# A change to a kernel

A Trainium2 kernel in raw Bass. Each change is traced through the code before it is run; then its result is given, and at the end why.

## The inputs

From the reference program:

~~~python
kernel_name = 'mk_seq_preln_d1_jaxref_r8_be3f04'
_drawn_inputs = setup_inputs
def setup_inputs(seed: int=0):
    np.random.seed(seed)
    _w = jnp.asarray
    def _L0_attn_setup():
        import jax, jax.numpy as jnp
        import numpy as np
        D_INNER, DT_RANK, D_STATE = (256, 64, 16)
        B_SZ, L = (2, 128)
        key = jax.random.key(seed)
        ks = jax.random.split(key, 4)
        x = jax.random.normal(ks[0], (B_SZ, L, D_INNER), dtype=jnp.float32)
        W_xproj = jax.random.normal(ks[1], (DT_RANK + 2 * D_STATE, D_INNER), dtype=jnp.float32) * (1.0 / np.sqrt(D_INNER))
        W_dt = jax.random.normal(ks[2], (D_INNER, DT_RANK), dtype=jnp.float32) * (1.0 / np.sqrt(DT_RANK))
        b_dt = jax.random.normal(ks[3], (D_INNER,), dtype=jnp.float32) * 0.01
        A_log = jnp.log(jnp.broadcast_to(jnp.arange(1, D_STATE + 1, dtype=jnp.float32), (D_INNER, D_STATE)))
        D = jnp.ones((D_INNER,), dtype=jnp.float32)
        return {'x': x, 'W_xproj': W_xproj, 'W_dt': W_dt, 'b_dt': b_dt, 'A_log': A_log, 'D': D}
    _L0_attn_in = _L0_attn_setup()
    def _L0_ffn_setup():
        import jax, jax.numpy as jnp
        import numpy as np
        B, S, D_IN, D_OUT, E = (4, 128, 256, 256, 32)
        MASK_DENSITY = 0.3
        THRESH = 0.5
        key = jax.random.key(seed)
        k_x, k_w, k_m, k_r = jax.random.split(key, 4)
        x = jax.random.normal(k_x, (B, S, D_IN), dtype=jnp.float32)
        bound = np.sqrt(1.0 / D_IN) * np.sqrt(3.0)
        weight = jax.random.uniform(k_w, (D_OUT, D_IN), minval=-bound, maxval=bound, dtype=jnp.float32)
        scale = jnp.ones((D_OUT,), dtype=jnp.float32)
        expert_masks = (jax.random.uniform(k_m, (E, D_OUT, D_IN)) < MASK_DENSITY).astype(jnp.float32)
        router_w = 0.01 * jax.random.normal(k_r, (E, D_IN), dtype=jnp.float32)
        return {'x': x, 'weight': weight, 'scale': scale, 'expert_masks': expert_masks, 'router_w': router_w}
    _L0_ffn_in = _L0_ffn_setup()
    _d = {'L0_attn_x': _L0_attn_in['x'], 'L0_attn_W_xproj': _L0_attn_in['W_xproj'], 'L0_attn_W_dt': _L0_attn_in['W_dt'], 'L0_attn_b_dt': _L0_attn_in['b_dt'], 'L0_attn_A_log': _L0_attn_in['A_log'], 'L0_attn_D': _L0_attn_in['D'], 'L0_ffn_weight': _L0_ffn_in['weight'], 'L0_ffn_scale': _L0_ffn_in['scale'], 'L0_ffn_expert_masks': _L0_ffn_in['expert_masks'], 'L0_ffn_router_w': _L0_ffn_in['router_w']}
    _x0 = _d['L0_attn_x']
    _d['L0_attn_x'] = jax.random.normal(jax.random.fold_in(jax.random.key(seed), 1), (2, 1024, 256), dtype=_x0.dtype)
    del _x0
    return _d
def setup_inputs(seed=0):
    import zlib
    import numpy as np
    out = dict(_drawn_inputs(seed))
    spreads = {'L0_attn_D': (1.0, 0.2), 'L0_ffn_scale': (1.0, 0.2)}
    factors = {'L0_attn_b_dt': 8.0}
    for name, (base, spread) in spreads.items():
        noise = np.random.default_rng([zlib.crc32(name.encode()), seed]).standard_normal(out[name].shape)
        drawn = base * np.exp(spread * noise) if base else spread * noise
        out[name] = jnp.asarray(drawn.astype(out[name].dtype))
    for name, factor in factors.items():
        out[name] = (out[name] * factor).astype(out[name].dtype)
    return out
~~~

## The kernel

This version passes the check below. Parts that the changes do not touch are left out, as marked.

~~~python
import concourse.bass as bass
from concourse import mybir
from contextlib import ExitStack
P = 128
B, L, D = 2, 1024, 256
R, N = 64, 16
E = 32
T = B * L
TB = T // P
LB = L // P
DH = D // P
HC = 512
LH = L // HC
M = 64
TILES = 64
SLOTS = TILES * M
BLOCKS = SLOTS // P
QUADS = TILES // 4
LOADS = QUADS // 2
ROW = 2 * D + 2
RING = 4
POOL_STATES = (2, 5, 8, 11, 14)
GROUPS = B * DH
TURNS = GROUPS * N
MASK_FROM = N + 4
SPAN = 2 * D + 2 - D
SKIP = 2 * T
EPS = 1e-5
C_ID, C_TRI, C_ONE, C_RE, C_TILE, C_GO, C_TOK, C_END = 0, 128, 256, 384, 416, 480, 992, 1008
def selective_scan_then_routed_ternary_ffn(nc, x, w_xproj, w_dt, b_dt, a_log, d_skip,
                                           weight, scale, masks, router_w, consts, out):
    fp32, fp16, bf16 = mybir.dt.float32, mybir.dt.float16, mybir.dt.bfloat16
    i32 = mybir.dt.int32
    ALU, ACT, AX = mybir.AluOpType, mybir.ActivationFunctionType, mybir.AxisListType
    xs = nc.dram_tensor("sorted_tokens", (SLOTS, ROW), fp32, kind="Internal").ap()
    bc_rows = nc.dram_tensor("bc_rows", (B, 2 * N, L), fp32, kind="Internal").ap()
    ctx = ExitStack()
    with ctx:
        def sb(name, shape, dt=fp32):
            return ctx.enter_context(nc.sbuf_tensor(name, shape, dt))
        def sem(name):
            return ctx.enter_context(nc.semaphore(name))
        cst = sb("cst", [P, C_END])
        ident = cst[:, C_ID:C_ID + P]
        ident16 = sb("ident16", [P, P], fp16)
# ... lines 46 to 52 left out
        rows = sb("rows", [P, TB, ROW])
# ... lines 54 to 63 left out
        scale_bc = sb("scale_bc", [P, D])
# ... lines 65 to 84 left out
        xs_sb = sb("xs_sb", [P, 4, 4, ROW])
# ... lines 86 to 92 left out
        wT = sb("wT", [P, E, DH, D], fp16)
        flat = "p a l -> p (a l)"
        before = prod[:, :, :].rearrange(flat)
# ... lines 96 to 104 left out
        after = dA[:, :, :].rearrange(flat)
# ... lines 106 to 108 left out
        xsT = xn[:, :, :].rearrange("p t d -> p (t d)")[:, 0:2 * 2 * 4 * 3 * M // 2].bitcast(fp16).rearrange(
            "p (j b q t) -> p j b q t", j=2, b=2, q=4)
        xsT_tiles = xsT.rearrange("p j b q (s t) -> p j (b q) s t", t=M)
        y_sb = cb[:, 0:2, :].rearrange("p j (q t d) -> p (j q) t d", t=2, d=D)
# ... lines 113 to 124 left out
        no_token = sb("no_token", [P, 8])
        to_token = sb("to_token", [P, 8], i32)
        zero = wT[:, E - 4:E, :, :].rearrange("p e h o -> p (e h o)").bitcast(fp32)[:, 0:ROW]
        bank = ctx.enter_context(nc.psum_tensor("bank", [P, 8, HC], fp32))
# ... lines 129 to 191 left out
        s_wm = sem("expert_weights_ready")
        s_wmp = sem("expert_weights_ready_from_gpsimd")
# ... lines 194 to 204 left out
        s_diffs = sem("scaled_diff_ready")
        s_tcol = sem("tile_experts_in_a_column")
        s_trow = sem("tile_experts_in_a_row")
        s_ex = sem("exp_ready")
        s_oh = sem("onehot_ready")
        s_inblk = sem("ranks_in_expert_ready")
        s_rank = sem("ranks_ready")
        s_pos = sem("positions_ready")
        s_te = sem("tile_experts_ready")
        s_scat = sem("scattered")
        s_xs = [sem(f"sorted_loaded{j}") for j in range(4)]
        s_xs0 = sem("first_quad_loaded")
        s_tps = sem("quad_transposed")
        s_tsb = sem("quad_evacuated")
        s_mm = sem("quad_multiplied")
        s_none = sem("no_token_found")
        s_to = sem("to_token_ready")
        s_ysb = sem("tiles_scaled")
        s_fin = sem("block_finished")
        s_out = [sem(f"quad_sent{f}") for f in range(4)]
        s_pad = sem("padding_zeroed")
        s_topw = sem("softmax_weights_ready")
        x_v = x.rearrange("b (t p) d -> p b t d", p=P)
        out_v = out.rearrange("b l d -> (b l) d")
        EARLY, LATE = 3, 4
        lanes = slice(R, 96)
        PROMPT = 2
        LAG = 3
        POOLED = TB - 4
        Q4 = TB // 4
        x1_bank = (2, 3, 4, 5, 5, 2, 3, 0)
        logit_bank = (6, 7)
        upto_bank, rank_bank, te_bank = 6, 4, 5
        sign_ps = bank[:, 1, :]
        diff, cand = ([bank[:, logit_bank[half], n * LB * E:(n + 1) * LB * E].rearrange("p (t e) -> p t e", e=E)
                       for half in range(B)] for n in range(2))
        where = bank[:, rank_bank, :].rearrange("p (t e) -> p t e", e=E)
        cnt, ntile = (bank[:, logit_bank[1], LB * E + n * E:LB * E + (n + 1) * E].bitcast(i32) for n in range(2))
        pos_f = bank[:, logit_bank[1], LB * E + 2 * E:LB * E + 2 * E + TB]
        pool_turns = [k for k in range(TURNS) if k % N in POOL_STATES]
        of_pool = [sum(1 for p in pool_turns if p < k) for k in range(TURNS + 1)]
        of_dve = [k - of_pool[k] for k in range(TURNS + 1)]
        masks_done = MASK_FROM + E
        def b_buffer(k):
            half = of_pool[k] % 2
            if k < masks_done:
                return yT[:, 1, half, :]
            return mask_sb[:, 2 * half:2 * half + 2, :, :].rearrange("p j h i -> p (j h i)")
        ROUTER_AT, CENTRE_AT, SIGNS_AT = MASK_FROM, MASK_FROM + 2, MASK_FROM + 4
        LOGITS_AT = {2 * N + 8 + t: t for t in range(LB)}
        HALF_LOGITS_AT = {3 * N + 8 + t: t for t in range(LB)}
        SOFT_AT = {1: 2, 4: 3, 11: 4, 13: 5, 15: 6, 17: 7}
        DELTA_AT = {2: 2, 5: 3, 12: 4, 14: 5, 16: 6, 18: 7}
        COPY_AT = {k + 1: m for k, m in DELTA_AT.items()}
        PROJECT_AT = {7: 0, 9: 1}
        HIGH_AT = {8: 0, 10: 1}
        MIDDLE_AT = {11: 0, 13: 1}
# ... lines 262 to 264 left out
        def _(sp):
            for q in range(4):
                sp.dma_start(x_sb[:, 4 * q:4 * q + 4, :], x_v[:, q // 2, 4 * (q % 2):4 * (q % 2) + 4, :]).then_inc(s_x[q], 16)
            sp.dma_start(w_nat[:, :, :], weight.rearrange("(h p) i -> p h i", p=P)).then_inc(s_late, 16)
            sp.dma_start(rw_nat[:, :], router_w).then_inc(s_late, 16)
            sp.dma_start(dsk[:, :], d_skip.rearrange("(h p) -> p h", p=P),
                         allow_slow_non_contiguous=True).then_inc(s_late, 16)
            sp.dma_start(scale_bc[:, :], scale.partition_broadcast(P)).then_inc(s_late, 16)
            def write_bc(b):
                sp.wait_ge(s_low, LH * (b + 1))
                sp.dma_start(bc_rows[b, :, :], xd[lanes, :]).then_inc(s_dump, 16)
            def load_c(k):
                b, n = k // (DH * N), k % N
                if k >= RING:
                    sp.wait_ge(s_prod, k - RING + 1)
                if k % (DH * N) == 0:
                    sp.wait_ge(s_dump, 16 * (b + 1))
                sp.dma_start(cb[:, k % RING, :], bc_rows[b, N + n, :].partition_broadcast(P)).then_inc(s_c[k % RING], 16)
            def load_b(i):
                k = pool_turns[i]
                b, n = k // (DH * N), k % N
                if i >= 2:
                    sp.wait_ge(s_scan, pool_turns[i - 2] + 1)
                if k >= masks_done:
                    sp.wait_ge(s_mps, E - 2 + 2 * (i % 2))
                sp.dma_start(b_buffer(k), bc_rows[b, n, :].partition_broadcast(P)).then_inc(s_bload[i % 2], 16)
            def write_zeros(blk):
                sp.dma_start(xs[blk * P:(blk + 1) * P, :], zero).then_inc(s_zeroed, 16)
            write_bc(0)
            load_c(0)
            load_c(1)
            if pool_turns:
                sp.wait_ge(s_xnps, 2 * DH * LH)
                load_b(0)
            load_c(2)
            load_c(3)
            if pool_turns:
                load_b(1)
            sp.wait_ge(s_zero, 1)
            for k in range(TURNS):
                for i in range(2, len(pool_turns)):
                    if k == max(pool_turns[i - 2], masks_done - 2 + 2 * (i % 2) if pool_turns[i] >= masks_done else 0):
                        load_b(i)
                if k + RING < TURNS - 1:
                    load_c(k + RING)
                if k < N:
                    write_zeros(2 * k)
                    write_zeros(2 * k + 1)
                if k == N - 4:
                    write_bc(1)
            xs_v = xs.rearrange("(g t p) c -> g p t c", t=4, p=P)
            sp.wait_ge(s_scat, 16 * TB)
            for g in range(LOADS):
                if g >= 4:
                    sp.wait_ge(s_tps, 2 * g - 6)
                    sp.wait_ge(s_fin, 4 * g - 12)
                if g == 0:
                    sp.dma_start(xs_sb[:, 0, 0:2, :], xs_v[0, :, 0:2, :]).then_inc(s_xs0, 16)
                    sp.dma_start(xs_sb[:, 0, 2:4, :], xs_v[0, :, 2:4, :]).then_inc(s_xs[0], 16)
                else:
                    sp.dma_start(xs_sb[:, g % 4, :, :], xs_v[g]).then_inc(s_xs[g % 4], 16)
        @block.gpsimd
        def _(pool):
            pool.memset(zero, 0.0).then_inc(s_zero, 1)
            pool.wait_ge(s_late, 16 * LATE)
            pool.wait_ge(s_cst, 16)
            pool.tensor_scalar(w_neg[:, :, :], w_nat[:, :, :], -0.25, None, ALU.is_lt).then_inc(s_sign, 1)
            pool.tensor_scalar(w_pos[:, :, :], w_nat[:, :, :], 0.25, None, ALU.is_gt).then_inc(s_sign, 1)
            pool.wait_ge(s_sign, 2)
            pool.tensor_tensor(w_nat[:, :, :], w_pos[:, :, :], w_neg[:, :, :], ALU.subtract).then_inc(s_wq, 1)
            for dh in range(DH):
                pool.tensor_scalar(diag_d[:, dh, :], ident, dsk[:, dh:dh + 1], None, ALU.mult).then_inc(s_diag, 1)
            pool.wait_ge(s_rstd, 2)
            for t in range(POOLED, TB):
                pool.tensor_scalar(xn[:, t, :], x_sb[:, t, :], mv[:, t, 0:1], rstd[:, t:t + 1],
                                   ALU.subtract, ALU.mult).then_inc(s_xnpool, 1)
            def bx(k):
                i, b, dh = of_pool[k], k // (DH * N), k // N % DH
                pool.wait_ge(s_bload[i % 2], 16 * (i // 2 + 1))
                pool.wait_ge(s_u, 2 if k < N else 4 if k < 2 * N else 8)
                pool.tensor_tensor(b_buffer(k), b_buffer(k), u[:, dh, b * L:(b + 1) * L], ALU.mult).then_inc(s_gbx, 1)
            def product(k):
                j = k % RING
                pool.wait_ge(s_c[j], 16 * (k // RING + 1))
                pool.wait_ge(s_scan, k + 1)
                if k >= RING:
                    pool.wait_ge(s_sum, k - 3)
                pool.tensor_tensor(prod[:, j, :], h[:, j, :], cb[:, j, :], ALU.mult).then_inc(s_prod, 1)
            def bc_subtract_high(c):
                pool.wait_ge(s_bchi, c + 1)
                pool.tensor_tensor(bc_rest[lanes, c, :], xd[lanes, c * HC:(c + 1) * HC], bc3[lanes, L + c * HC:L + (c + 1) * HC],
                                   ALU.subtract).then_inc(s_rest, 1)
                pool.wait_ge(s_rest, c + 1)
            def bc_subtract_middle(c):
                pool.wait_ge(s_bcmid, c + 1)
                pool.tensor_tensor(bc_low[lanes, c, :], bc_rest[lanes, c, :], bc_mid[lanes, c, :], ALU.subtract).then_inc(s_bclow, 1)
                pool.wait_ge(s_bclow, c + 1)
# ... lines 362 to 375 left out
            pool.tensor_tensor(mine, mine, wqT[:, :, :].rearrange("p h o -> p (h o)").unsqueeze(1).to_broadcast([P, 8, DH * D]),
                               ALU.mult).then_inc(s_wmp, 1)
            for q in range(Q4 // 2):
                pool.wait_ge(s_hi, q + 1)
# ... lines 380 to 382 left out
            pool.wait_ge(s_zeroed, 16 * BLOCKS)
            for t in range(TB):
                if t == 0 or t == PROMPT:
                    pool.wait_ge(s_pos, 1 if t == 0 else 2)
                if t % LB == 0:
                    pool.wait_ge(s_topw, t // LB + 1)
                if t >= LB and t % 4 == 0:
                    pool.wait_ge(s_lov, t // 4 - Q4 // 2 + 1)
                pool.indirect_dma_start(xs, bass.IndirectOffsetOnAxis(ap=pos[:, t:t + 1], axis=0),
                                        rows[:, t, :], None).then_inc(s_scat, 16)
            pool.memset(xsT_tiles[:, :, :, 1, :].rearrange("p j a t -> p (j a) t"), 0.0).then_inc(s_pad, 1)
            for q in range(QUADS):
                f = q % 4
                for blk in range(2):
                    pool.wait_ge(s_fin, q * 2 + (blk + 1))
                    pool.indirect_dma_start(out_v, bass.IndirectOffsetOnAxis(ap=to_token[:, 2 * f + blk:2 * f + blk + 1], axis=0),
                                            y_sb[:, f, blk, :], None, bounds_check=T - 1, oob_is_err=False).then_inc(s_out[f], 16)
            for f in range(4):
                pool.wait_ge(s_out[f], 32 * (QUADS // 4))
        @block.scalar
        def _(act):
# ... lines 404 to 406 left out
            act.dma_start(bdt[:, :], b_dt.rearrange("(h p) -> p h", p=P),
                          allow_slow_non_contiguous=True).then_inc(s_early, 16)
            act.dma_start(alog[:, :, :], a_log.rearrange("(h p) n -> p h n", p=P)).then_inc(s_alog, 16)
            act.preload_act_table_set("natural_log_exp_and_others")
            def rstd_guess(n, blocks):
                act.wait_ge(s_ve, n)
                act.activation(lnv[:, blocks], ve[:, blocks], ACT.Ln).then_inc(s_lnv, 1)
                act.wait_ge(s_lnv, n)
                act.activation(r0[:, blocks], lnv[:, blocks], ACT.Exp, scale=-0.5).then_inc(s_r0, 1)
            def xnT_out(b, q, src):
                act.wait_ge(s_xnps, DH * LH * b + q + 1)
                dh, c = q % DH, q // DH
                act.activation(xnT[:, dh, b * L + c * HC:b * L + (c + 1) * HC], src, ACT.Copy).then_inc(s_xnsb, 1)
            def low_out(b, c, src):
                act.wait_ge(s_xd, LH * b + c + 1)
                if b:
                    act.wait_ge(s_z, DH * LH)
                    act.wait_ge(s_bc3, LH)
                    act.wait_ge(s_dump, 16)
                act.activation(xd[:, c * HC:(c + 1) * HC], src[0:96, :], ACT.Copy).then_inc(s_low, 1)
            def soft_part(m, src):
                dh = m // 2 % DH
                bias = bdt[:, dh:dh + 1]
# ... lines 430 to 434 left out
                act.activation(zb[:, m % 4, :], src, ACT.Identity, bias=bias)
                act.activation(soft[:, m % 4, :], src, ACT.Abs, bias=bias).then_inc(s_abs, 1)
                act.wait_ge(s_abs, m + 1)
                act.activation(soft[:, m % 4, :], soft[:, m % 4, :], ACT.Exp, scale=-1.0).then_inc(s_exp, 1)
                act.wait_ge(s_exp, m + 1)
                act.activation(soft[:, m % 4, :] if m < 2 else delta_ps, soft[:, m % 4, :], ACT.Ln, bias=1.0).then_inc(s_soft, 1)
            def delta_out(m):
                dh, c = m // 2 % DH, m % 2
                cols = slice(m // 4 * L + c * HC, m // 4 * L + (c + 1) * HC)
                act.wait_ge(s_u, m + 1)
                act.activation(delta[:, dh, cols], delta_ps, ACT.Copy).then_inc(s_dsb, 1)
            def bc_move(c, part):
                src = (bc_mid, bc_low)[part]
                act.activation(bc3[32 * part:32 * part + 32, L + c * HC:L + (c + 1) * HC], src[lanes, c, :],
                               ACT.Copy).then_inc(s_bc3, 1)
            rstd_guess(1, slice(0, LB))
            wd_ps, wx_ps = bank[0:R, 6, 0:D], bank[:, 6, D:D + DH * 96]
# ... lines 452 to 465 left out
            def load_mask(e):
                act.dma_start(mask_sb[:, e % 4, :, :], masks[e:e + 1, :, :].rearrange("e (h p) i -> p (e h) i", p=P)
                              ).then_inc(s_mask[e % 4], 16)
            def mask_out(e):
                act.wait_ge(s_mps, e + 1)
                if e + 4 < E:
                    load_mask(e + 4)
                if e == E - 4:
                    act.wait_ge(s_zeroed, 16 * BLOCKS)
                act.activation(wT[:, e, :, :].rearrange("p h o -> p (h o)"), mask_ps, ACT.Copy).then_inc(s_wt, 1)
            def decay(k):
                b, dh, n = k // (DH * N), k // N % DH, k % N
                if k in pool_turns:
                    to = b_ps[k % 2]
                    if k >= 2:
                        act.wait_ge(s_scan, k - 1)
                else:
                    to = dA[:, k % RING, :]
                    if k >= RING:
                        act.wait_ge(s_scan, k - 3)
                act.activation(to, delta[:, dh, b * L:(b + 1) * L], ACT.Exp, scale=a_neg[:, dh, n:n + 1]).then_inc(s_da, 1)
            def y_out(g, c=None):
                act.wait_ge(s_sum, N * (g + 1) if c is None else TURNS + c)
                cols = slice(0, L) if c is None else slice(c * HC, (c + 1) * HC)
                act.activation(yT[:, g // DH, g % DH, cols], yacc[:, cols], ACT.Copy).then_inc(s_yT, 1)
# ... lines 491 to 531 left out
            act.activation(tri_bf[:, :], cst[:, C_TRI:C_TRI + P], ACT.Copy).then_inc(s_cast, 1)
            act.activation(ones_bf[:, :], cst[:, C_ONE:C_ONE + P], ACT.Copy).then_inc(s_cast, 1)
            def x1_out(r):
                act.wait_ge(s_yps, r + 1)
                act.activation(x1[:, 2 * r:2 * r + 2, :], bank[:, x1_bank[r], :].rearrange("p (t d) -> p t d", d=D),
                               ACT.Copy).then_inc(s_x1, 1)
            def apply(t):
                act.activation(xn[:, t, :], x1[:, t, :], ACT.Identity, scale=rstd[:, t:t + 1],
                               bias=shift[:, t:t + 1]).then_inc(s_xn2, 1)
            def high_part(q):
                act.activation(high_low[:, 4 * q:4 * q + 4, 0:D], xn[:, 4 * q:4 * q + 4, :], ACT.Copy).then_inc(s_hi, 1)
            def exp_of(half):
                t = slice(half * LB, (half + 1) * LB)
                act.wait_ge(s_diffs, half + 1)
                act.activation(ex[:, t, :], ex[:, t, :], ACT.Exp).then_inc(s_ex, 1)
# ... lines 547 to 579 left out
            act.wait_ge(s_xn2v, 4)
            high_part(3)
            def quad_out(q, j, head=False):
                act.wait_ge(s_tps, q + 1)
                if not head:
                    act.wait_ge(s_mm, q - 1)
                act.activation(xsT_tiles[:, j, :, 0::2, :], bank[:, j, :].bitcast(fp16).rearrange("p (a s t) -> p a s t", s=2, t=M),
                               ACT.Copy).then_inc(s_tsb, 1)
            act.wait_ge(s_pad, 1)
            quad_out(0, 0, head=True)
            quad_out(1, 1, head=True)
            with act.Fori(1, QUADS // 2) as i:
                for j in range(2):
                    quad_out(i * 2 + j, j)
        @block.vector
        def _(dve):
            step = [0]
            def then_next(ins):
                step[0] += 1
                ins.then_inc(s_dve, 1)
                dve.wait_ge(s_dve, step[0])
            def norm_stats(blocks, src=x_sb, between=None):
                for t in range(blocks.start, blocks.stop):
                    if x_wait and t % 4 == 0:
                        dve.wait_ge(s_x[t // 4], 16)
                    last = dve.bn_stats(st[:, t, :], src[:, t, :])
# ... lines 606 to 610 left out
                then_next(last)
                dve.tensor_scalar(ve[:, blocks], mv[:, blocks, 1], EPS, None, ALU.add).then_inc(s_ve, 1)
                if between is not None:
                    between(1)
            def norm_apply(n, blocks, done, src=x_sb, apply=None):
                dve.wait_ge(s_r0, n)
                then_next(dve.tensor_tensor(rr[:, blocks], r0[:, blocks], r0[:, blocks], ALU.mult))
                then_next(dve.tensor_tensor(rt[:, blocks], rr[:, blocks], ve[:, blocks], ALU.mult))
                then_next(dve.tensor_scalar(rr[:, blocks], rt[:, blocks], -0.5, 1.5, ALU.mult, ALU.add))
                dve.tensor_tensor(rstd[:, blocks], rr[:, blocks], r0[:, blocks], ALU.mult).then_inc(s_rstd, 1)
                dve.wait_ge(s_rstd, n)
                for t in range(blocks.start, blocks.stop if apply is None else apply):
                    dve.tensor_scalar(xn[:, t, :], src[:, t, :], mv[:, t, 0:1], rstd[:, t:t + 1],
                                      ALU.subtract, ALU.mult).then_inc(done, 1)
            def bc_parts():
                half = [slice(c * HC, (c + 1) * HC) for c in range(LH)]
# ... lines 627 to 631 left out
                for n, one in enumerate(steps):
                    for c in range(LH):
                        if n:
                            dve.wait_ge(s_dve, step[0] - 1)
                        else:
                            dve.wait_ge(s_low, c + 1)
                        one(c).then_inc(s_dve, 1)
                        step[0] += 1
                for c in range(LH):
                    dve.wait_ge(s_dve, step[0] - 1 + c)
                    dve.tensor_copy(bc3[32:64, half[c]], bc_low[lanes, c, :]).then_inc(s_bc3, 1)
            def bc_high(c):
                dve.wait_ge(s_low, LH + c + 1)
                dve.tensor_copy(bc3[lanes, L + c * HC:L + (c + 1) * HC], xd[lanes, c * HC:(c + 1) * HC]).then_inc(s_bchi, 1)
            def bc_middle(c):
                dve.wait_ge(s_rest, c + 1)
                dve.tensor_copy(bc_mid[lanes, c, :], bc_rest[lanes, c, :]).then_inc(s_bcmid, 1)
            def delta_u(m):
                b, dh, c = m // 4, m // 2 % DH, m % 2
                cols = slice(b * L + c * HC, b * L + (c + 1) * HC)
                dve.wait_ge(s_soft, m + 1)
                to = delta[:, dh, cols] if m < 2 else delta_ps
                dve.scalar_tensor_tensor(to, zb[:, m % 4, :], 0.0, soft[:, m % 4, :] if m < 2 else to, ALU.max, ALU.add).then_inc(s_delta, 1)
                dve.wait_ge(s_delta, m + 1)
                dve.tensor_tensor(u[:, dh, cols], to, xnT[:, dh, cols], ALU.mult).then_inc(s_u, 1)
# ... lines 657 to 717 left out
            def rstd_and_shift(half):
                blocks = slice(half * LB, half * LB + LB)
                dve.wait_ge(s_r0, half + 3)
                then_next(dve.tensor_tensor(rr[:, blocks], r0[:, blocks], r0[:, blocks], ALU.mult))
                then_next(dve.tensor_tensor(rt[:, blocks], rr[:, blocks], ve[:, blocks], ALU.mult))
                then_next(dve.tensor_scalar(rr[:, blocks], rt[:, blocks], -0.5, 1.5, ALU.mult, ALU.add))
                dve.tensor_tensor(rstd[:, blocks], rr[:, blocks], r0[:, blocks], ALU.mult).then_inc(s_rstd, 1)
                dve.wait_ge(s_rstd, half + 3)
                dve.scalar_tensor_tensor(shift[:, blocks], mv[:, blocks, 0], -1.0, rstd[:, blocks],
                                         ALU.mult, ALU.mult).then_inc(s_shift, 1)
            from_end = cst[:, C_RE:C_RE + E].unsqueeze(1).to_broadcast([P, LB, E])
            def largest(half):
                t = slice(half * LB, (half + 1) * LB)
                dve.wait_ge(s_logit, half + 1)
                then_next(dve.tensor_reduce(mx[:, t], diff[half], AX.X, ALU.max))
                dve.tensor_tensor(diff[half], diff[half], mx[:, t].unsqueeze(2).to_broadcast([P, LB, E]), ALU.subtract).then_inc(s_diff, 1)
            def one_hot(half):
                t = slice(half * LB, (half + 1) * LB)
                dve.wait_ge(s_diff, half + 1)
                then_next(dve.scalar_tensor_tensor(cand[half], diff[half], 0.0, from_end, ALU.is_equal, ALU.mult))
                then_next(dve.tensor_reduce(first[:, t], cand[half], AX.X, ALU.max))
                dve.tensor_tensor(oh[:, t, :], cand[half], first[:, t].unsqueeze(2).to_broadcast([P, LB, E]), ALU.is_equal).then_inc(s_oh, 1)
            def scaled(half):
                t = slice(half * LB, (half + 1) * LB)
                dve.tensor_tensor(ex[:, t, :], diff[half], rstd[:, t].unsqueeze(2).to_broadcast([P, LB, E]),
                                  ALU.mult).then_inc(s_diffs, 1)
            def weights(half):
                t = slice(half * LB, (half + 1) * LB)
                dve.wait_ge(s_ex, half + 1)
                then_next(dve.tensor_reduce(se[:, t], ex[:, t, :], AX.X, ALU.add))
                dve.reciprocal(top_w[:, t], se[:, t])
                dve.tensor_copy(token[:, t], cst[:, C_TOK + half * LB:C_TOK + (half + 1) * LB]).then_inc(s_topw, 1)
# ... lines 750 to 784 left out
            then_next(dve.tensor_scalar(past, incl[0:TILES, :], cst[0:TILES, C_TOK:C_TOK + 1], None, ALU.is_lt))
            dve.tensor_reduce(te_f, past, AX.X, ALU.add).then_inc(s_tcol, 1)
            dve.wait_ge(s_trow, 1)
            dve.tensor_scalar(te[:, :], bank[0:1, te_bank, 0:TILES], float(E - 1), None, ALU.min).then_inc(s_te, 1)
            dve.wait_ge(s_wt, E)
            dve.wait_ge(s_w2, 4)
            dve.wait_ge(s_wps, 5)
            for e in range(0, E - 8, 8):
                eight = wT[:, e:e + 8, :, :].rearrange("p e h o -> p e (h o)")
                dve.tensor_tensor(eight, eight, sign_ps.unsqueeze(1).to_broadcast([P, 8, DH * D]), ALU.mult).then_inc(s_wm, 1)
            def finish(q, s, times, sent=None):
                f, rows_of = s % 4, xs_sb[:, s // 2, 2 * (s % 2):2 * (s % 2) + 2, :]
                here = slice(2 * f, 2 * f + 2)
                dve.wait_ge(s_xs0 if s == 0 and sent is None else s_xs[s // 2], times)
                if sent is not None:
                    dve.wait_ge(s_out[f], sent)
                dve.tensor_scalar(no_token[:, here], rows_of[:, :, SPAN - 1], 0.0, float(SKIP), ALU.is_equal, ALU.mult).then_inc(s_none, 1)
                dve.wait_ge(s_mm, q + 1)
                dve.tensor_tensor(y_sb[:, f, :, :], bank[:, 2 + f, :].rearrange("p (t d) -> p t d", t=2),
                                  scale_bc[:, :].unsqueeze(1).to_broadcast([P, 2, D]), ALU.mult).then_inc(s_ysb, 1)
                dve.wait_ge(s_none, q + 1)
                dve.scalar_tensor_tensor(to_token[:, here], no_token[:, here], -1.0, rows_of[:, :, SPAN - 1],
                                         ALU.add, ALU.add).then_inc(s_to, 1)
                dve.wait_ge(s_ysb, q + 1)
                dve.wait_ge(s_to, q + 1)
                for blk in range(2):
                    dve.scalar_tensor_tensor(y_sb[:, f, blk, :], y_sb[:, f, blk, :], rows_of[:, blk, SPAN - 2:SPAN - 1],
                                             rows_of[:, blk, SPAN:SPAN + D], ALU.mult, ALU.add).then_inc(s_fin, 1)
            for s in range(8):
                finish(s, s, 16, sent=32 if s >= 4 else None)
            with dve.Fori(1, QUADS // 8) as i:
                for s in range(8):
                    finish(i * 8 + s, s, i * 16 + 16, sent=i * 64 + 32 * (s // 4))
        @block.tensor
        def _(pe):
            wd_ps, wx_ps = bank[0:R, 6, 0:D], bank[:, 6, D:D + DH * 96]
            pe.wait_ge(s_cst, 16)
            pe.wait_ge(s_early, 16 * EARLY)
# ... lines 823 to 826 left out
            mm.then_inc(s_wps, 1)
            def turn_xn(b, q, dst):
                dh, c = q % DH, q // DH
                for t in range(4):
                    blk = b * LB + 4 * c + t
                    if blk < POOLED:
                        pe.wait_ge(s_xn, blk + 1)
                    else:
                        pe.wait_ge(s_xnpool, blk - POOLED + 1)
                    mm = pe.transpose(dst[:, t * P:(t + 1) * P], xn[:, blk, dh * P:(dh + 1) * P], ident)
                mm.then_inc(s_xnps, 1)
            def project(b, c, dst):
                cols = slice(b * L + c * HC, b * L + (c + 1) * HC)
                pe.wait_ge(s_xnsb, DH * LH * b + DH * (c + 1))
                for dh in range(DH):
                    mm = pe.matmul(dst[0:96, :], wxT[:, dh, :], xnT[:, dh, cols], start=(dh == 0), stop=(dh == DH - 1))
                mm.then_inc(s_xd, 1)
            def delta_in(m, dst):
                b, dh, c = m // 4, m // 2 % DH, m % 2
                pe.wait_ge(s_low, LH * b + c + 1)
                pe.matmul(dst, wdT[:, dh * P:(dh + 1) * P], xd[0:R, c * HC:(c + 1) * HC], start=True, stop=True).then_inc(s_z, 1)
            for q in range(DH * LH):
                turn_xn(0, q, bank[:, q, :])
# ... lines 850 to 855 left out
            def prepare(k):
                if k in SOFT_AT:
                    m = SOFT_AT[k]
                    pe.wait_ge(s_abs, m)
                    pe.wait_ge(s_low, LH if m < 4 else B * LH)
                    delta_in(m, w_ps)
                if k in PROJECT_AT:
                    c = PROJECT_AT[k]
                    pe.wait_ge(s_abs, 4)
                    pe.wait_ge(s_low, LH + c)
                    project(1, c, w_ps)
# ... lines 867 to 869 left out
            def b_rows(k):
                b, n = k // (DH * N), k % N
                if k >= 2:
                    pe.wait_ge(s_scan, k - 1)
                for c in range(LH):
                    cols = slice(b * L + c * HC, b * L + (c + 1) * HC)
                    mm = pe.matmul(b_ps[k % 2][:, c * HC:(c + 1) * HC], pick[:, n:n + 1].to_broadcast([96, P]),
                                   bc3[:, cols], start=True, stop=True)
                mm.then_inc(s_bready, 1)
            def turn_signs(dst):
                for ic in range(DH):
                    for oc in range(DH):
                        mm = pe.transpose(dst[:, ic * D + oc * P:ic * D + (oc + 1) * P],
                                          w_nat[:, oc, ic * P:(ic + 1) * P], ident)
                mm.then_inc(s_wps, 1)
            def turn_mask(e, j, times):
                pe.wait_ge(s_mask[j], times)
                pe.wait_ge(s_wt, e)
                for ic in range(DH):
                    for oc in range(DH):
                        mm = pe.transpose(mask_ps[:, ic * D + oc * P:ic * D + (oc + 1) * P],
                                          mask_upper[:, j, oc, ic * P:(ic + 1) * P], ident_bf[:, :])
                mm.then_inc(s_mps, 1)
            def skip_and_residual(g, t):
                b, dh = g // DH, g % DH
                cols = yacc[:, t * P:(t + 1) * P]
                pe.matmul(cols, diag_d[:, dh, :], xnT[:, dh, b * L + t * P:b * L + (t + 1) * P],
                          start=False, stop=False, skip_group_check=True)
                pe.matmul(cols, x_sb[:, b * LB + t, dh * P:(dh + 1) * P], ident,
                          start=False, stop=False, skip_group_check=True)
            def sums(k, j, first=False, last=False, apart=False):
                if k < TURNS - 1:
                    pe.wait_ge(s_prod, k + 1)
                for c in range(LH):
                    if k == TURNS - 1:
                        pe.wait_ge(s_last, c + 1)
                    mm = pe.matmul(yacc[:, c * HC:(c + 1) * HC], ident, prod[:, j, c * HC:(c + 1) * HC],
                                   start=first, stop=last, skip_group_check=True)
                    if apart and c == 0:
                        mm.then_inc(s_sum, 1)
                mm.then_inc(s_sum, 1)
# ... lines 911 to 919 left out
            def logits(half, t, dh, first):
                return pe.matmul(bank[:, logit_bank[half], t * E:(t + 1) * E], yT[:, half, dh, t * P:(t + 1) * P],
                                 rw_mid[:, dh, :], start=first, stop=(dh == DH - 1), skip_group_check=True)
            def last_c_row():
                k = TURNS - 1
                pe.wait_ge(s_scan, k)
                for c in range(LH):
                    cols = slice(L + c * HC, L + (c + 1) * HC)
                    mm = pe.matmul(b_ps[(k + 1) % 2][:, c * HC:(c + 1) * HC], pick[:, N + k % N:N + k % N + 1].to_broadcast([96, P]),
                                   bc3[:, cols], start=True, stop=True)
                mm.then_inc(s_crow, 1)
# ... lines 931 to 977 left out
            def turn_x1(r):
                for t in range(2):
                    for dh in range(DH):
                        blk = 2 * r + t
                        mm = pe.transpose(bank[:, x1_bank[r], t * D + dh * P:t * D + (dh + 1) * P],
                                          yT[:, blk // LB, dh, (blk % LB) * P:(blk % LB + 1) * P], ident)
                mm.then_inc(s_yps, 1)
# ... lines 985 to 999 left out
            for r in range(4, 8):
                turn_x1(r)
            def keep_clock(n, dst):
                for _ in range(n):
                    pe.matmul(dst, ident16[:, :], wqT[:, :, :].rearrange("p h o -> p (h o)"), start=True, stop=True)
            pe.wait_ge(s_oh, 2)
            pe.wait_ge(s_cast, 3)
            oh_f = oh[:, :, :].rearrange("p t e -> p (t e)")
            pe.matmul(bank[:, upto_bank, :].rearrange("p (e t) -> p e t", e=E), ones_bf[:, :], oh[:, :, :].rearrange("p t e -> p e t"),
                      start=True, stop=True)
            pe.matmul(bank[:, rank_bank, :], tri_bf[:, :], oh_f, start=True, stop=True).then_inc(s_rank, 1)
            turn_signs(sign_ps)
            pe.wait_ge(s_x1, 8)
            pe.wait_ge(s_tcol, 1)
            pe.matmul(bank[0:1, te_bank, 0:TILES], te_f, ident[0:TILES, 0:TILES], start=True, stop=True).then_inc(s_trow, 1)
            pe.wait_ge(s_te, 1)
            pe.wait_ge(s_scat, 16 * TB)
            keep_clock(8, bank[:, 5, :])
            pe.wait_ge(s_wm, E // 8 - 1)
            pe.wait_ge(s_wmp, 1)
            def turn(q, s, times, head=False):
                j = s % 2
                pe.wait_ge(s_xs0 if s == 0 and head else s_xs[s // 2], times)
                if not head:
                    pe.wait_ge(s_tsb, q - 1)
                tps = bank[:, j, :].bitcast(fp16)
                parts = xs_sb[:, s // 2, 2 * (s % 2):2 * (s % 2) + 2, 0:D].bitcast(fp16)
                for blk in range(2):
                    for part in range(4):
                        at = (4 * blk + part) * P
                        mm = pe.transpose(tps[:, at:at + P], parts[:, blk, part * P:(part + 1) * P], ident16[:, :])
                mm.then_inc(s_tps, 1)
            def experts_of(q):
                _, experts = nc.values_load_multi_w_load_instructions(
                    te[0:1, bass.ds(q * 4, 4)], engines=[mybir.EngineType.PE], min_val=0, max_val=E - 1,
                    skip_runtime_bounds_check_because="VectorE takes the minimum with E - 1, and a count is not negative")
                return experts
            def multiply(q, f, experts, head=False):
                pe.wait_ge(s_tsb, q + 1)
                if not head:
                    pe.wait_ge(s_ysb, q - 3)
                for tile in range(4):
                    blk, odd = tile // 2, tile % 2
                    for part in range(4):
                        mm = pe.matmul(bank[:, 2 + f, blk * D:(blk + 1) * D],
                                       xsT[:, f % 2, blk, part, odd * M:odd * M + P],
                                       wT[:, bass.ds(experts[tile], 1), part % 2, :].rearrange("p e o -> p (e o)"),
                                       start=(odd == 0 and part == 0), stop=(odd == 1 and part == 3))
                mm.then_inc(s_mm, 1)
            experts = [experts_of(q) for q in range(2)]
            for s in range(8):
                turn(s, s, 16, head=(s < 2))
                if s:
                    multiply(s - 1, (s - 1) % 4, experts[(s - 1) % 2], head=(s < 5))
                    experts[(s - 1) % 2] = experts_of(s + 1)
            with pe.Fori(1, QUADS // 8) as i:
                for s in range(8):
                    turn(i * 8 + s, s, i * 16 + 16)
                    multiply(i * 8 + (s - 1), (s - 1) % 4, experts_of(i * 8 + (s - 1)))
            multiply(QUADS - 1, 3, experts_of(QUADS - 1))
_INS = ['L0_attn_x', 'L0_attn_W_xproj', 'L0_attn_W_dt', 'L0_attn_b_dt', 'L0_attn_A_log', 'L0_attn_D',
        'L0_ffn_weight', 'L0_ffn_scale', 'L0_ffn_expert_masks', 'L0_ffn_router_w']
def _constants():
    import numpy as np
    c = np.zeros((P, C_END), np.float32)
    c[:, C_ID:C_ID + P] = np.eye(P)
    c[:, C_TRI:C_TRI + P] = np.triu(np.ones((P, P)), 1) - 1
    c[:, C_ONE:C_ONE + P] = 1.0
    c[:, C_RE:C_RE + E] = E - np.arange(E)
    c[:, C_TILE:C_TILE + TILES] = np.arange(TILES)
    c[:, C_GO:C_GO + E * TB] = np.arange(E * TB) % TB > 0
    c[:, C_TOK:C_TOK + TB] = 1 + np.arange(P)[:, None] + P * np.arange(TB)
    return c
def kernel(**inputs):
# ... lines 1074 to 1079 left out
    for name in _INS + ["constants"]:
        a = _constants() if name == "constants" else _np.ascontiguousarray(inputs[name])
        arrays[f"in_{name}_dram"] = a
        args.append(nc.dram_tensor(f"in_{name}_dram", a.shape, _mybir.dt.from_np(a.dtype), kind="ExternalInput").ap())
    args.append(nc.dram_tensor("out_0_dram", (B, L, D), _mybir.dt.float32, kind="ExternalOutput").ap())
# ... lines 1085 to 1088 left out
~~~

## The check

Each version is built for the chip and then run in the instruction-level simulator with its race detector on. The run must end, and the outputs must be finite and agree with the reference within bounds. A version can fail by a data race, a semaphore race, a deadlock, NaN or inf, wrong values, a read of memory that it has not written, or a refusal by the build. The simulator fills memory that was never written with NaN and refuses most reads of bytes that still belong to an earlier tile. The race detector takes semaphore waits and drains, with what follows from them, as order. Queue order serves between TensorE's matmuls and transposes, except in the row-tile case below; on another engine it does not order a compute instruction's write after an earlier compute instruction's read, whatever the distance. It also counts as data races, when nothing orders them, two engines on one PSUM bank and 32-partition quadrant, reads included; two matmuls from different row tiles of one tiling mode into one bank and quadrant; and two Pool instructions in which different Q7 cores both read or both write the same 16 partitions, the cores being counted from each operand's start partition. A wait on an engine's compute instruction covers its earlier compute instructions. Most reads of SBUF or PSUM bytes last written under another tensor's name are refused, padding included.

## Change 1, to the kernel above

~~~diff
--- before.py
+++ after.py
@@ -213,7 +213,10 @@
         s_te = sem("tile_experts_ready")
         s_scat = sem("scattered")
         s_xs = [sem(f"sorted_loaded{j}") for j in range(4)]
-        s_xs0 = sem("first_quad_loaded")
+        s_xs0 = [sem(f"first_quad_block_loaded{n}") for n in range(2)]
+        s_tps0 = sem("first_block_transposed")
+        s_tsb0 = sem("first_block_evacuated")
+        s_mm0 = sem("first_block_multiplied")
         s_tps = sem("quad_transposed")
         s_tsb = sem("quad_evacuated")
         s_mm = sem("quad_multiplied")
@@ -236,6 +239,7 @@
         logit_bank = (6, 7)
         upto_bank, rank_bank, te_bank = 6, 4, 5
         sign_ps = bank[:, 1, :]
+        first_tps, first_y = bank[:, 6, 0:D].bitcast(fp16), bank[:, 7, 0:D]
         diff, cand = ([bank[:, logit_bank[half], n * LB * E:(n + 1) * LB * E].rearrange("p (t e) -> p t e", e=E)
                        for half in range(B)] for n in range(2))
         where = bank[:, rank_bank, :].rearrange("p (t e) -> p t e", e=E)
@@ -319,7 +323,8 @@
                     sp.wait_ge(s_tps, 2 * g - 6)
                     sp.wait_ge(s_fin, 4 * g - 12)
                 if g == 0:
-                    sp.dma_start(xs_sb[:, 0, 0:2, :], xs_v[0, :, 0:2, :]).then_inc(s_xs0, 16)
+                    for n in range(2):
+                        sp.dma_start(xs_sb[:, 0, n:n + 1, :], xs_v[0, :, n:n + 1, :]).then_inc(s_xs0[n], 16)
                     sp.dma_start(xs_sb[:, 0, 2:4, :], xs_v[0, :, 2:4, :]).then_inc(s_xs[0], 16)
                 else:
                     sp.dma_start(xs_sb[:, g % 4, :, :], xs_v[g]).then_inc(s_xs[g % 4], 16)
@@ -586,7 +591,15 @@
                 act.activation(xsT_tiles[:, j, :, 0::2, :], bank[:, j, :].bitcast(fp16).rearrange("p (a s t) -> p a s t", s=2, t=M),
                                ACT.Copy).then_inc(s_tsb, 1)
             act.wait_ge(s_pad, 1)
-            quad_out(0, 0, head=True)
+            for blk in range(2):
+                if blk == 0:
+                    act.wait_ge(s_tps0, 1)
+                    src, done = first_tps, s_tsb0
+                else:
+                    act.wait_ge(s_tps, 1)
+                    src, done = bank[:, 0, :].bitcast(fp16)[:, 4 * P:8 * P], s_tsb
+                act.activation(xsT_tiles[:, 0, 4 * blk:4 * blk + 4, 0::2, :], src.rearrange("p (a s t) -> p a s t", s=2, t=M),
+                               ACT.Copy).then_inc(done, 1)
             quad_out(1, 1, head=True)
             with act.Fori(1, QUADS // 2) as i:
                 for j in range(2):
@@ -795,7 +808,7 @@
             def finish(q, s, times, sent=None):
                 f, rows_of = s % 4, xs_sb[:, s // 2, 2 * (s % 2):2 * (s % 2) + 2, :]
                 here = slice(2 * f, 2 * f + 2)
-                dve.wait_ge(s_xs0 if s == 0 and sent is None else s_xs[s // 2], times)
+                dve.wait_ge(s_xs[s // 2], times)
                 if sent is not None:
                     dve.wait_ge(s_out[f], sent)
                 dve.tensor_scalar(no_token[:, here], rows_of[:, :, SPAN - 1], 0.0, float(SKIP), ALU.is_equal, ALU.mult).then_inc(s_none, 1)
@@ -810,7 +823,31 @@
                 for blk in range(2):
                     dve.scalar_tensor_tensor(y_sb[:, f, blk, :], y_sb[:, f, blk, :], rows_of[:, blk, SPAN - 2:SPAN - 1],
                                              rows_of[:, blk, SPAN:SPAN + D], ALU.mult, ALU.add).then_inc(s_fin, 1)
-            for s in range(8):
+            def finish_first():
+                for blk in range(2):
+                    one, here = xs_sb[:, 0, blk, :], slice(blk, blk + 1)
+                    dve.wait_ge(s_xs0[blk], 16)
+                    no = dve.tensor_scalar(no_token[:, here], one[:, SPAN - 1:SPAN], 0.0, float(SKIP), ALU.is_equal, ALU.mult)
+                    if blk == 0:
+                        then_next(no)
+                        dve.wait_ge(s_mm0, 1)
+                    else:
+                        no.then_inc(s_none, 1)
+                        dve.wait_ge(s_mm, 1)
+                        dve.wait_ge(s_none, 1)
+                    y = dve.tensor_tensor(y_sb[:, 0, blk, :], first_y if blk == 0 else bank[:, 2, D:2 * D], scale_bc[:, :], ALU.mult)
+                    to = dve.scalar_tensor_tensor(to_token[:, here], no_token[:, here], -1.0, one[:, SPAN - 1:SPAN], ALU.add, ALU.add)
+                    if blk == 0:
+                        then_next(to)
+                    else:
+                        y.then_inc(s_ysb, 1)
+                        to.then_inc(s_to, 1)
+                        dve.wait_ge(s_ysb, 1)
+                        dve.wait_ge(s_to, 1)
+                    dve.scalar_tensor_tensor(y_sb[:, 0, blk, :], y_sb[:, 0, blk, :], one[:, SPAN - 2:SPAN - 1],
+                                             one[:, SPAN:SPAN + D], ALU.mult, ALU.add).then_inc(s_fin, 1)
+            finish_first()
+            for s in range(1, 8):
                 finish(s, s, 16, sent=32 if s >= 4 else None)
             with dve.Fori(1, QUADS // 8) as i:
                 for s in range(8):
@@ -1013,13 +1050,11 @@
             pe.wait_ge(s_tcol, 1)
             pe.matmul(bank[0:1, te_bank, 0:TILES], te_f, ident[0:TILES, 0:TILES], start=True, stop=True).then_inc(s_trow, 1)
             pe.wait_ge(s_te, 1)
-            pe.wait_ge(s_scat, 16 * TB)
-            keep_clock(8, bank[:, 5, :])
-            pe.wait_ge(s_wm, E // 8 - 1)
-            pe.wait_ge(s_wmp, 1)
+            pe.wait_ge(s_scat, 16 * (TB - 2))
+            keep_clock(16, bank[:, 5, :])
             def turn(q, s, times, head=False):
                 j = s % 2
-                pe.wait_ge(s_xs0 if s == 0 and head else s_xs[s // 2], times)
+                pe.wait_ge(s_xs[s // 2], times)
                 if not head:
                     pe.wait_ge(s_tsb, q - 1)
                 tps = bank[:, j, :].bitcast(fp16)
@@ -1047,11 +1082,34 @@
                                        start=(odd == 0 and part == 0), stop=(odd == 1 and part == 3))
                 mm.then_inc(s_mm, 1)
             experts = [experts_of(q) for q in range(2)]
-            for s in range(8):
-                turn(s, s, 16, head=(s < 2))
-                if s:
-                    multiply(s - 1, (s - 1) % 4, experts[(s - 1) % 2], head=(s < 5))
-                    experts[(s - 1) % 2] = experts_of(s + 1)
+            def turn_first(blk):
+                pe.wait_ge(s_xs0[blk], 16)
+                parts = xs_sb[:, 0, blk, 0:D].bitcast(fp16)
+                dst = first_tps if blk == 0 else bank[:, 0, :].bitcast(fp16)[:, 4 * P:8 * P]
+                for part in range(4):
+                    mm = pe.transpose(dst[:, part * P:(part + 1) * P], parts[:, part * P:(part + 1) * P], ident16[:, :])
+                mm.then_inc(s_tps0 if blk == 0 else s_tps, 1)
+            def multiply_first(blk):
+                pe.wait_ge(s_tsb0 if blk == 0 else s_tsb, 1)
+                dst = first_y if blk == 0 else bank[:, 2, D:2 * D]
+                for odd in range(2):
+                    for part in range(4):
+                        mm = pe.matmul(dst, xsT[:, 0, blk, part, odd * M:odd * M + P],
+                                       wT[:, bass.ds(experts[0][2 * blk + odd], 1), part % 2, :].rearrange("p e o -> p (e o)"),
+                                       start=(odd == 0 and part == 0), stop=(odd == 1 and part == 3))
+                mm.then_inc(s_mm0 if blk == 0 else s_mm, 1)
+            for blk in range(2):
+                turn_first(blk)
+            pe.wait_ge(s_wm, E // 8 - 1)
+            pe.wait_ge(s_wmp, 1)
+            turn(1, 1, 16, head=True)
+            for blk in range(2):
+                multiply_first(blk)
+            experts[0] = experts_of(2)
+            for s in range(2, 8):
+                turn(s, s, 16)
+                multiply(s - 1, (s - 1) % 4, experts[(s - 1) % 2], head=(s < 5))
+                experts[(s - 1) % 2] = experts_of(s + 1)
             with pe.Fori(1, QUADS // 8) as i:
                 for s in range(8):
                     turn(i * 8 + s, s, i * 16 + 16)
~~~

### Trace

1. Hunks in order.
 - Semaphores: `s_xs0` becomes a pair; `s_tps0`, `s_tsb0`, `s_mm0` are new.
 - Names: `first_tps` is bank 6, bytes 0..1023 as fp16 (512 columns); `first_y` is bank 7, columns 0..255.
 - SP: the load of `xs_sb[:, 0, 0:2, :]` is split in two DMAs.
 - ScalarE: `quad_out(0, 0, head=True)` becomes two evacuations.
 - VectorE: `finish` loses its `s_xs0` choice; `finish_first` replaces `finish(0, 0, 16)`.
 - TensorE: the wait on `s_scat` drops from 16*TB to 16*(TB-2); `keep_clock` goes from 8 to 16; the waits on `s_wm` and `s_wmp` move later; `turn_first` and `multiply_first` replace quad 0.

2. SP. `xs_v[0, :, n:n + 1, :]` has shape [128, 1, 514], as has `xs_sb[:, 0, n:n + 1, :]`. Each DMA raises its own semaphore by 16, and readers wait for 16. SP has already passed `sp.wait_ge(s_scat, 16 * TB)`, so all scatters have landed. `s_xs[0]` still gets 16 from blocks 2:4, then 16 from g = 4, which waits for `s_tps` ≥ 2 and `s_fin` ≥ 4.

3. Does `s_tps` ≥ 2 at g = 4 still cover the readers of slot 0? `s_tps` is raised by `turn_first(1)` to 1 and by `turn(1, 1, ...)` to 2. Block 0's transposes are earlier on TensorE, so they are covered. `s_fin` ≥ 4 covers the VectorE finish of quads 0 and 1: `finish_first` adds 1 per block, two in all. The counts match the old ones.

4. The wait `pe.wait_ge(s_scat, 16 * (TB - 2))`. All sixteen scatters share one semaphore, so 224 can be reached by a mixture of their increments. Does any access rest on 224 meaning fourteen landed scatters? What follows is `keep_clock(16, bank[:, 5, :])`, which reads `ident16` and `wqT` and writes bank 5. Neither operand is scatter data. The old wait of 256 was a full count, and this one is a partial count with more increments possibly outstanding. Each SWDGE completion is sixteen +1 steps; the threshold 224 is reachable by different DMAs' increments.

5. Does a detector call that a semaphore race? Class C is "a wait that different increments can meet". The Pool queue issues scatters with no wait for an earlier one's completion, apart from `s_pos`, `s_topw` and `s_lov`. Scatters 14 and 15 may be in flight with scatter 13. Thus with sixteen DMAs in flight, the fourteen that meet 224 are not fixed. The Trainium skill's DMA page warns of exactly this arithmetic: when DMAs in flight share one semaphore, a wait below the total can pass before an earlier one has landed.
 The neighbours in this program show what shared waits already exist. `sp.wait_ge(s_dump, 16 * (b + 1))` has one DMA in flight: `write_bc(1)` follows the wait for 16 on the same SP queue. `s_zeroed` is waited at the total 16*BLOCKS. `s_late` is waited at 16*LATE, with LATE = 4 and four DMAs shown. `s_early` is waited at 16*EARLY, the total. `s_xs[j]`: g = 4 is issued after consumers took the first load. `s_bload[i % 2]` and `s_c[j]` are one per slot. `s_out[f]` needs a look: two DMAs per quad, and waits at multiples of 32; the next pair on f is issued after `s_fin`, behind `dve.wait_ge(s_out[f], sent)`. So every printed wait of the old kernel on a DMA semaphore names a count that only one set of increments can meet.

6. Is the order of the last scatters closed by something else? `pool.indirect_dma_start(xs, ...)` for t = 13, 14, 15: t % 4 == 0 gives waits only at 8 and 12. Nothing lies between 13, 14 and 15. The skill says that nothing orders DMAs across the engines and that completion is not FIFO. So `s_scat` ≥ 224 can be met with some increments of t = 15 landed and some of t = 13 not. The old line waited for 256, the total. Of the new lines this one stands alone in form.

7. Does the data also race? Real readers of `xs` are SP's loads behind 256, so no byte depends on 224. The suspicion is confined to the semaphore rule itself.

8. Bank 6 for `first_tps`. Earlier users: `upto_bank` = 6, written by the ones matmul, read on VectorE in partly omitted lines; `logit_bank[0]` = 6 before it. TensorE passed `pe.wait_ge(s_te, 1)`, which VectorE raises after `past`, `te_f` and, on the printed lines, all preceding VectorE work on ranks. A wait on an engine's compute instruction covers its earlier compute instructions, so VectorE's reads of bank 6 are done. ScalarE's reads of bank 6 would be in omitted lines; `exp_of` reads `ex`, in SBUF.

9. Bank 7 for `first_y`. It holds `cnt`, `ntile`, `pos_f` and the logits of half 1, all VectorE work preceding `s_te` as far as printed. `weights(1)` uses `ex` and `se`, in SBUF. `scaled(half)` reads `diff[half]` on bank 7; its place is in omitted lines, yet `exp_of` needs it, and the omitted lines cannot settle more. The VectorE read of bank 7 in `finish_first` waits for `s_mm0`.

10. Bank 0: `turn_first(1)` writes bank 0, bytes 1024..2047, while ScalarE reads bank 6, so the split banks avoid a collision. ScalarE then reads bank 0 behind `s_tps` ≥ 1. `x1_bank` has 0 as its last entry; `pe.wait_ge(s_x1, 8)` closes that read.

11. Bank 1 is `sign_ps`, read by VectorE for `s_wm`. The old waits on `s_wm` and `s_wmp` stood before every turn. Now `turn_first` uses banks 6 and 0 only, and the waits precede `turn(1, 1, ...)`, which writes bank 1. Closed. `multiply_first` reads `wT` after both waits too.

12. Bank 2: `multiply_first(1)` writes columns 256..511, then VectorE reads behind `s_mm` ≥ 1. Quad 1 uses bank 3. Quad 4 returns to bank 2 behind `s_ysb` ≥ q-3 = 1, which the block 1 multiply raises.
 Bank 2's start=True for block 1 starts a fresh region. Quad 4's odd/part groups run one after another, as before.

13. ScalarE counts: `s_tsb0` 1, `s_tsb` 1 from block 1, then `quad_out(1, 1)` 2. `turn(2, 2, 16)` waits `s_tsb` ≥ 1; that also covers bank 0's read. `xsT_tiles[:, 0, 0:4, 0::2, :]` is [128, 4, 2, 64] and the source is 512 columns as (4, 2, 64). Shapes agree. `s_pad` covers slot 1. The write lies over `xn`, with `act.wait_ge(s_pad, 1)` after the Pool work, as before.

14. VectorE: `no` for block 0 goes through `then_next`, so `no_token` is done. `y` for block 0 carries no increment, but `then_next(to)` follows; a wait on `to` covers the earlier `y`. Block 1 waits `s_ysb` and `s_to` ≥ 1. Later `finish(1, 1, ...)` waits `s_none` ≥ 2, with one from block 1: matching. `y_sb` and `to_token` for Pool are behind `s_fin` ≥ 1 and 2. `y_sb` over `cb` has the same earlier uses as before.

15. Experts: `experts[0][2*blk + odd]` gives tiles 0..3, equal to the old order. `experts[0] = experts_of(2)` before s = 2 replaces the one formerly loaded at s = 1; s = 2 multiplies quad 1 with `experts[1]`, then loads quad 3. Matching. Deadlock: `turn(1)` waits `s_xs[0]` = 16, which SP sends unconditionally.

16. Weighing. Data, banks, counts and shapes close on printed lines. The one open fault is `pe.wait_ge(s_scat, 16 * (TB - 2))`, a partial count over sixteen DMAs in flight that different increments can meet. It is met on every schedule, because scatters 14 and 15 are issued without any order to that wait. The forecast is a semaphore race there. The remaining doubt is whether queue issue or an omitted line gives those scatters an order.

Verdict before the run: it fails with a semaphore race (chance of passing: 13 in 100).

### Result

The version failed with a semaphore race.

~~~text
SemaphoreRace: PE (I-2944) waits for semaphore $188 scattered >= 224, which can be met by Pool (I-636) (incremented it to 16), Pool (I-639) (incremented it to 32), Pool (I-643) (incremented it to 48), Pool (I-646) (incremented it to 64), Pool (I-649) (incremented it to 80), Pool (I-652) (incremented it to 96), Pool (I-655) (incremented it to 112), Pool (I-658) (incremented it to 128), Pool (I-663) (incremented it to 144), Pool (I-666) (incremented it to 160), Pool (I-669) (incremented it to 176), Pool (I-672) (incremented it to 192), Pool (I-676) (incremented it to 208), Pool (I-679) (incremented it to 224) and also by Pool (I-643) (incremented it to 48), Pool (I-646) (incremented it to 64), Pool (I-649) (incremented it to 80), Pool (I-652) (incremented it to 96), Pool (I-655) (incremented it to 112), Pool (I-658) (incremented it to 128), Pool (I-663) (incremented it to 144), Pool (I-666
~~~

## Trying a fix

Step 5 found it: all sixteen scatters raise $188 `scattered`, so PE's 224, `16 * (TB - 2)`, is met by Pool (I-636) to (I-679) or by a set without (I-636) and (I-639); the message is cut in that second set. A second semaphore for the last two scatters makes 224 a total.

~~~diff
--- before.py
+++ after.py
@@ -213,4 +213,5 @@
         s_te = sem("tile_experts_ready")
         s_scat = sem("scattered")
+        s_scat_last = sem("last_two_scattered")
         s_xs = [sem(f"sorted_loaded{j}") for j in range(4)]
         s_xs0 = [sem(f"first_quad_block_loaded{n}") for n in range(2)]
@@ -318,5 +319,6 @@
                     write_bc(1)
             xs_v = xs.rearrange("(g t p) c -> g p t c", t=4, p=P)
-            sp.wait_ge(s_scat, 16 * TB)
+            sp.wait_ge(s_scat, 16 * (TB - 2))
+            sp.wait_ge(s_scat_last, 16 * 2)
             for g in range(LOADS):
                 if g >= 4:
@@ -395,5 +397,5 @@
                     pool.wait_ge(s_lov, t // 4 - Q4 // 2 + 1)
                 pool.indirect_dma_start(xs, bass.IndirectOffsetOnAxis(ap=pos[:, t:t + 1], axis=0),
-                                        rows[:, t, :], None).then_inc(s_scat, 16)
+                                        rows[:, t, :], None).then_inc(s_scat if t < TB - 2 else s_scat_last, 16)
             pool.memset(xsT_tiles[:, :, :, 1, :].rearrange("p j a t -> p (j a) t"), 0.0).then_inc(s_pad, 1)
             for q in range(QUADS):
~~~

Scatters 0 to 13 raise `s_scat` to exactly 224 and the last two raise `s_scat_last` to 32, so every printed wait on these two semaphores names a total. SP still waits for all sixteen before loading `xs`, and `turn_first` stands behind those loads. TensorE's earlier start touches only bank 5 and settled operands. A left-out wait for 256 on `s_scat` would deadlock, and a hidden fault in the split quad remains possible; both look unlikely. Chance of passing: 85 in 100.

The patched version passed the check.

The pass confirms that separate counts for the first fourteen and last two scatters leave no ambiguous wait, and that no left-out line deadlocks on the old total of 256. The run is the simulator's; the patched version was not run on a chip. The patch cures the fault at the cost of one more semaphore: TensorE still starts `keep_clock` after fourteen scatters, and SP still waits for all sixteen.

## Why change 1 failed

For a wait for at least a count, an increment that it did not count is safe when it is ordered after the wait, or after the increments that the wait counted. The last two scatters had neither order. Before the change the wait named the total, 16 * 16 = 256, so no increment was left over.

On a chip the loose wait would probably change only timing. What follows it is `keep_clock`, which reads `ident16` and `wqT`; the loads that read `xs` stayed behind SP's wait for 256. So only the checker objects.

The trace in hindsight. Steps 4 to 6 decided it: one semaphore, sixteen DMAs in flight, a threshold below the total. Step 7 rightly found no data behind the wait.

Step 16's doubt, whether queue issue or an omitted line orders the scatters, is settled by the message: neither does for this wait. Steps 8 and 9 leaned on left-out lines for earlier uses of banks 6 and 7; the patched version keeps those new uses, and passed.

To carry over. When a wait on a semaphore shared by several DMAs in flight is lowered below their total, check whether the increments that meet it are fixed; a subset to be waited for needs its own semaphore and its own full count, or the other increments an order after the wait or after the increments that it counts.
